# A change to a kernel

A Trainium2 kernel in raw Bass. Each change is traced through the code before it is run; then its result is given, and at the end why.

## The inputs

From the reference program:

~~~python
kernel_name = 'mk_perceiver_d1_seqx_r4_138c11'
~~~

The reference program's inputs, by name, type and shape:

~~~text
x: float32 [32, 64, 256]
ctx_1024: float32 [32, 1601, 256]
L0_xattn_Wq: float32 [256, 256]
L0_xattn_bq: float32 [256]
L0_xattn_Wk: float32 [256, 256]
L0_xattn_bk: float32 [256]
L0_xattn_Wv: float32 [256, 256]
L0_xattn_bv: float32 [256]
L0_xattn_Wp: float32 [256, 256]
L0_xattn_bp: float32 [256]
L0_attn_attn_circuit_params: float32 [16, 16]
L0_attn_ffn_circuit_params: float32 [16]
L0_attn_w1: float32 [1024, 16]
L0_attn_b1: float32 [1024]
L0_attn_w2: float32 [256, 1024]
L0_attn_b2: float32 [256]
L0_attn_gamma1: float32 [256]
L0_attn_beta1: float32 [256]
L0_attn_gamma2: float32 [256]
L0_attn_beta2: float32 [256]
L0_ffn_sg: float32 [704, 256]
L0_ffn_su: float32 [704, 256]
L0_ffn_sd: float32 [256, 704]
L0_ffn_rg: float32 [7, 704, 256]
L0_ffn_ru: float32 [7, 704, 256]
L0_ffn_rd: float32 [7, 256, 704]
L0_ffn_wr: float32 [7, 256]
L0_ffn_rb: float32 [7]
~~~

## The kernel

This version passes the check below. Parts that the changes do not touch are left out, as marked.

~~~python
import numpy as np
from contextlib import ExitStack
import concourse.bass as bass
from concourse import mybir
F32 = mybir.dt.float32
F32R = mybir.dt.float32r
ALU = mybir.AluOpType
ACT = mybir.ActivationFunctionType
AX = mybir.AxisListType
P = 128
B, SQ, D = 32, 64, 256
SK = 1601
H, HD = 16, 16
# ... lines 14 to 21 left out
NT = B * SQ // P
NH = NC * B
# ... lines 24 to 32 left out
HALF = PAIRS // NC
RING, TURNED = 6, 5
OWN, DIAG, EXTRA, KEPT, PARITY = slice(0, 2), slice(2, 34), slice(34, 35), slice(35, 36), (slice(36, 68), slice(68, 100))
SCALE = float(HD) ** 0.5
EPS = 1e-5
FF = 1024
FC = FF // P
E, EI = 7, 704
EC = -(-EI // P)
NEXP = E + 1
# ... lines 43 to 46 left out
BJ = BR // P
TOPK = 2
NBLK = (TOPK * TOK + E * (BR - 1)) // BR
HEAD = TOK // BR // 2
NALL = NBLK + 2 * HEAD
SLOTS = NBLK * BJ
PLACES = (1 + TOPK * NT) * P
ASIDE = 528
COMBINED_IN = {NALL - 3: range(0, 4), NALL - 2: range(4, 9), NALL - 1: range(9, NT)}
TWO_PI_PARTS = (6.28125, 2.0 * np.pi - 6.28125)
ROUND = 12582912.0
def quads(h):
    return ((1, 1), (0, 0), (0, 1), (1, 0)) if h % 2 else ((0, 0), (0, 1), (1, 0), (1, 1))
def turned_slot(h, i):
    return 4 if h % 2 and i == 0 else i
def steps_in(h):
    n = h // 2
    if h < 0:
        plan = [[(0, 4), (0, 5), (0, 6)], [(0, 7), (0, 8), (0, 9)], [(0, 10), (0, 11), (0, 12)], [(0, 13), (0, 14), (1, 0)]]
    elif h % 2 == 0:
        plan = [[(n + 1, 1)], [(n + 1, 2), (n + 1, 3)], [(n + 1, 4), (n + 1, 5)], [(n + 1, 6), (n + 1, 7), (n + 1, 8)]]
    else:
        plan = [[], [(n + 1, 9), (n + 1, 10), (n + 1, 11)], [(n + 1, 12), (n + 1, 13)], [(n + 1, 14), (n + 2, 0)]]
    return [[z for z in quarter if z[0] < B] for quarter in plan]
class Chain:
    def __init__(self, eng, sem):
        self.eng, self.sem, self.n = eng, sem, 0
    def __call__(self, ins):
        self.n += 1
        ins.then_inc(self.sem, 1)
        return self.n
    def wait(self, n=None):
        self.eng.wait_ge(self.sem, self.n if n is None else n)
def attention_and_circuit(nc, ctxT, x, wq, bq, wk, bk, wv, bv, wp, rows, ident, marks, x1_scr, x1_mv, x1_by, x1_rs, x1_ex, w1, b1, w2, wr, rb, rows_scr,
                          wgu, wd, tri, counts):
    with ExitStack() as ctx:
        sb = lambda n, s, d=F32: ctx.enter_context(nc.sbuf_tensor(n, s, d))
        ps = lambda n, s: ctx.enter_context(nc.psum_tensor(n, s, F32))
        sem = lambda n: ctx.enter_context(nc.semaphore(n))
        with ExitStack() as circuit:
            sbc = lambda n, s, d=F32: circuit.enter_context(nc.sbuf_tensor(n, s, d))
            psc = lambda n, s: circuit.enter_context(nc.psum_tensor(n, s, F32))
            x1, id_sb, row, w2_sb = sbc("f_x1", [P, NT, D]), sbc("f_id", [P, P]), sbc("f_rows", [P, 6, D]), sbc("f_w2", [P, FC, D])
            q_row, stats, mv = sbc("f_qrow", [P, 2, HD]), sbc("f_st", [P, NT, 6]), sbc("f_mv", [P, NT, 2])
# ... lines 91 to 103 stand in the diff
            ahead = ((gu_raw[:, 1], wgu[0]), (d_raw[:, 1], wd[0]), (tri_sb[:], tri), (cnt_sb[:], counts))
        raw = sb("a_raw", [P, SKP])
        wq_sb = raw[:, 0:NC * D].rearrange("p (k d) -> p k d", k=NC)
        c_hi, c_lo = sb("a_chi", [P, 2, NC, SKP], F32R), sb("a_clo", [P, 2, NC, SKP], F32R)
        w_hi, w_lo = sb("a_whi", [P, 2, NC, D], F32R), sb("a_wlo", [P, 2, NC, D], F32R)
        keys = sb("a_keys", [P, NC, QK * KG])
        v_even = sb("a_v0", [P, KT, D])
        q_all, q_own = sb("a_q", [P, NC, TOK]), sb("a_qown", [P, 2, NC, 2, SQ])
        probs = sb("a_probs", [P, RING, HALF, W])
        pT = sb("a_pT", [P, TURNED, HALF, W])
        v_odd = sb("a_v1", [P, KT, D])
        v_of = lambda n: v_odd if n % 2 else v_even
        early = probs[:].rearrange("p s j k -> p (s j k)")
        w_raw = early[:, 0:2 * NC * D].rearrange("p (w k d) -> p w k d", w=2, k=NC)
        first_ctx = early[:, 2 * NC * D:2 * NC * (D + SKP)].rearrange("p (s k c) -> p s k c", s=2, k=NC)
        unset = early[:, 2 * NC * (D + SKP):]
        rows_in = pT[:].rearrange("p s j k -> p (s j k)")
        x_sb = rows_in[:, 0:NT * D].rearrange("p (t d) -> p t d", d=D)
        rowsT = rows_in[:, NT * D:NT * D + NC * TOK].rearrange("p (k t) -> p k t", k=NC)
        rows_stats, rows_mv = sb("q_stats", [P, NT, 6]), sb("q_mv", [P, NT, 2])
        rows_vare, rows_expo, rows_rstd = sb("q_vare", [P, NT]), sb("q_expo", [P, NT]), sb("q_rstd", [P, NT])
        bq_sb = sb("q_bq", [P, NC])
        bk_sb, bv_sb = sb("a_bk", [P, NC]), sb("a_bv", [P, NC])
        wp_sb = sb("a_wp", [P, NC, D])
        bp_sb = sb("a_bp", [P, D])
        a_id_sb = sb("a_id", [P, P])
        mark = sb("a_marks", [P, 100])
        tick = sb("a_tick", [P, 1])
        nmax, lowest, bias = sb("a_nmax", [P, 2, HALF * HALF]), sb("a_low", [HALF * HALF, 2, 32]), sb("a_bias", [P, 2, HALF * HALF])
        esum, extra, sums = sb("a_esum", [P, 2, HALF, 4]), sb("a_ex", [P, HALF]), sb("a_sums", [P, 2, HALF, 4])
        sums_in = sb("a_sin", [32, HALF, 4, 32])
        inverse, o_part = sb("a_inv", [32, HALF * 4]), sb("a_op", [P, 2, 4 * SQ])
        oT = sb("a_oT", [P, NC, P])
        x_t = sb("a_x", [P, D])
        x_stats = sb("a_xst", [P, 6])
        ps_s, ps_k0, ps_m, ps_o, ps_k1 = ps("a_pss", [P, HALF, 512]), ps("a_psk", [P, 512]), ps("a_psm", [P, 512]), ps("a_pso", [P, 512]), ps("a_psl", [P, 512])
        step_bank = lambda at: ps_k1 if at % 2 else ps_k0
        x_all_loaded = [sem(f"q_xl{g}") for g in range(3)]
        wq_loaded = sem("q_w_loaded")
        stat_done, aggr_done, rows_var_done, pow_done, norm_done = (
            sem("q_stat"), sem("q_aggr"), sem("q_var"), sem("q_pow"), sem("q_norm"))
        q_rows_filled, q_rows_copied, q_filled, q_ready_all, q_owned = (
            sem("q_tf"), sem("q_tc"), sem("q_qf"), sem("q_qr"), sem("q_qo"))
        w_loaded, w_hi_done, ctx0_hi_done, ctx0_split = sem("a_wl"), sem("a_wh"), sem("a_c0"), sem("a_c0s")
        const_loaded, first_loaded, ctx_loaded, x_loaded = sem("a_cl"), sem("a_fl"), sem("a_ctxl"), sem("a_xl")
        w_split, ctx_hi_done, ctx_split, cleared, ticked = sem("a_ws"), sem("a_ch"), sem("a_cs"), sem("a_bz"), sem("a_tk")
        kv_filled, kv_copied = sem("a_kvf"), sem("a_kvc")
        s_filled, max_ready, max_turned, max_reduced, max_spread, bias_ready = (
            sem("a_sf"), sem("a_mr"), sem("a_mt"), sem("a_mre"), sem("a_ms"), sem("a_br"))
        exp_done, extra_ready, sums_ready, sums_spread, turned = sem("a_ed"), sem("a_er"), sem("a_sur"), sem("a_sus"), sem("a_tu")
        o_filled, total_filled, inverse_ready, sums_filled, o_copied, o_scaled, o_ready = (
            sem("a_of"), sem("a_tf"), sem("a_iv"), sem("a_suf"), sem("a_oc"), sem("a_os"), sem("a_or"))
        bv_laid, bv_filled, bp_ready = sem("a_bvl"), sem("a_bvf"), sem("a_bpr")
        y_filled, x1_biased, x1_ready, x1_summed, x1_free = sem("a_yf"), sem("a_xb"), sem("a_x1r"), sem("a_x1s"), sem("a_x1f")
        loaded, by_set, expo_set, zero_stored, stored, dv = sem("f_ld"), sem("f_by"), sem("f_es"), sem("f_zs"), sem("f_st"), sem("f_dv")
        GROUPS = ((0, 2), (2, 2), (4, 4), (8, 4), (12, 2), (14, 2))
        UNITS = NT // 2
        units_to = lambda g: (GROUPS[g][0] + GROUPS[g][1]) // 2
        group_of = [g for g, (_, n) in enumerate(GROUPS) for _ in range(n // 2)]
        x1_loaded = [sem(f"f_xl{g}") for g in range(len(GROUPS))]
        var_done, rstd_done, scale_set, centred = ([sem(f"f_{n}{i}") for i in range(4)] for n in ("vd", "rd", "ss", "ce"))
        rounded, reduced, zeroed, cosines = sem("f_ro"), sem("f_re"), sem("f_hz"), sem("f_co")
        w1_split, q_centred, q_angle, q_cosines, q_ready = sem("f_w1s"), sem("f_qce"), sem("f_qa"), sem("f_qc"), sem("f_qr")
        qt_filled, qt_copied, h_filled, h_copied, f_filled, f_added = sem("f_qf"), sem("f_qtc"), sem("f_hf"), sem("f_hc"), sem("f_ff"), sem("f_fa")
        x2_ready = sem("f_x2")
        xt_filled, xt_copied, l_filled, l_copied = sem("f_xf"), sem("f_xc"), sem("f_lf"), sem("f_lc")
        block = ctx.enter_context(nc.Block())
# ... lines 171 to 183 stand in the diff
            "relu.34 relu.35 relu.36 relu.37 relu.38 relu.39 relu.40 centre2.3 relu.41 relu.42 centre3.2 relu.43 relu.44 relu.45 relu.46 relu.47 centre3.3 "
            "centre2.4 copy_x.1 centre3.4 copy_x.2 copy_x.3 centre2.5 copy_x.4 copy_x.5 copy_x.6 centre3.5 copy_x.7 ")
        PE_ORDER = order(
            "weigh.0 project.0 turn_q.0 expand.0 expand.1 expand.2 expand.3 expand.4 expand.5 expand.6 expand.7 contract.0 turn_q.1 expand.8 "
            "expand.9 expand.10 expand.11 turn_q.2 expand.12 expand.13 expand.14 expand.15 expand.16 expand.17 contract.1 expand.18 expand.19 expand.20 expand.21 "
            "turn_q.3 expand.22 expand.23 expand.24 expand.25 contract.2 expand.26 expand.27 turn_q.4 expand.28 contract.3 expand.29 expand.30 turn_x.0 expand.31 "
            "turn_q.5 expand.32 contract.4 contract.5 expand.33 expand.34 expand.35 expand.36 expand.37 expand.38 expand.39 expand.40 expand.41 expand.42 "
# ... lines 191 to 197 stand in the diff
        flat = lambda z, g: z[:, tiles(g), :].rearrange("p t d -> p (t d)")
        by_head = lambda z, g: z[:, tiles(g), :].rearrange("p t (h d) -> p (t h) d", d=HD)
# ... lines 200 to 207 stand in the diff
        row_bank = lambda i: (ps_k0[:], ps_m[:], ps_o[:], ps_k1[:])[i % 4]
        @block.sync
        def _(sp):
            def load_ctx(n, k):
                sp.dma_start(raw[:], ctxT[n, :, k, :]).then_inc(ctx_loaded, 16)
            def load_x(i, tiles):
                sp.dma_start(x_sb[:, tiles, :], x[tiles].rearrange("t p d -> p t d")).then_inc(x_all_loaded[i], 16)
            load_x(0, slice(0, GT))
            for dst, src in ((a_id_sb[:], ident), (wq_sb, wq), (bq_sb[:], bq), (mark[:], marks)):
                sp.dma_start(dst, src).then_inc(wq_loaded, 16)
            load_x(1, slice(GT, 2 * GT))
            load_x(2, slice(2 * GT, NT))
            sp.dma_start(w_raw[:, 0], wk).then_inc(w_loaded, 16)
            sp.dma_start(w_raw[:, 1], wv).then_inc(w_loaded, 16)
            sp.dma_start(first_ctx[:, 0], ctxT[0]).then_inc(first_loaded, 16)
            for dst, src in ((bk_sb[:], bk), (bv_sb[:], bv), (wp_sb[:], wp), (bp_sb[:], rows[:, 0])):
                sp.dma_start(dst, src).then_inc(const_loaded, 16)
            sp.wait_ge(first_loaded, 16)
            sp.dma_start(first_ctx[:, 1], ctxT[1]).then_inc(first_loaded, 16)
            sp.wait_ge(q_filled, NC * NG)
            def period(h):
                n, k = h // 2, h % 2
                t = h // 4 - 1
                if h % 4 == 0 and t >= 0:
                    sp.wait_ge(x1_free, 16 * t + 1)
                    sp.dma_start(x_t[:], x[t]).then_inc(x_loaded, 16)
                if n + 2 < B:
                    sp.wait_ge(ctx_split, NC * (n + 1) + k)
                    load_ctx(n + 2, k)
                if h % 4 == 1 and t >= 0:
                    sp.wait_ge(x1_summed, 2 * t + 2)
                    sp.dma_start(x1_scr[t], x_t[:]).then_inc(x1_free, 16)
            for h in range(NH - 2):
                period(h)
            sp.wait_ge(kv_filled, STEPS * B)
            for dst, src in ((row[:], rows), (id_sb[:], ident), (b1_sb[:], b1), (w2_sb[:], w2), (wr_sb[:], wr), (rb_sb[:], rb)):
                sp.dma_start(dst, src).then_inc(loaded, 16)
# ... lines 245 to 248 left out
            sp.dma_start(w1_raw, w1).then_inc(loaded, 16)
# ... lines 250 to 254 left out
            sp.wait_ge(zeroed, HEADS_ZERO)
# ... lines 256 to 264 left out
        def _(pool):
# ... lines 266 to 268 left out
            def ctx_low(n, k, src):
                pool.wait_ge(ctx_hi_done, NC * (n - 1) + k + 1)
                for q in range(QK):
                    cols = slice(q * W, (q + 1) * W)
                    last = nc.gpsimd.tensor_tensor(out=c_lo[:, n % 2, k, cols], in0=src[:, cols], in1=c_hi[:, n % 2, k, cols].bitcast(F32), op=ALU.subtract)
# ... lines 274 to 280 left out
            def less_extra(h, i):
# ... lines 282 to 290 left out
                nc.gpsimd.tensor_tensor(out=sums[:, h % 2, :, 2 * e + r], in0=esum[:, h % 2, :, 2 * e + r], in1=extra[:], op=ALU.subtract).then_inc(sums_ready, 1)
            def spread_sums(h):
# ... lines 293 to 295 left out
                nc.gpsimd.tensor_tensor(out=sums_in[:].rearrange("p j q b -> p (j q) b"),
                                        in0=inverse[:].unsqueeze(2).to_broadcast([32, 4 * HALF, 32]),
                                        in1=mark[0:32, DIAG].unsqueeze(1).to_broadcast([32, 4 * HALF, 32]), op=ALU.mult).then_inc(sums_spread, 1)
            def gather(h):
                n, m = h // 2, h % 2
                b = n % 2
                pool.wait_ge(o_copied, h + 1)
                nc.gpsimd.tensor_tensor(out=o_part[:, h % 2, 0:P], in0=o_part[:, h % 2, 0:P], in1=o_part[:, h % 2, P:2 * P], op=ALU.mult).then_inc(o_scaled, 1)
                pool.wait_ge(o_scaled, h + 1)
                if h % 4 == 0 and h > 0:
                    pool.wait_ge(y_filled, h // 4)
                nc.gpsimd.tensor_tensor(out=oT[:, m, SQ * b:SQ * (b + 1)], in0=o_part[:, h % 2, 0:SQ], in1=o_part[:, h % 2, SQ:2 * SQ], op=ALU.add).then_inc(o_ready, 1)
# ... lines 308 to 327 left out
            def period(h):
                n, k = h // 2, h % 2
                if h > 1:
                    gather(h - 2)
# ... lines 332 to 364 left out
            pool.wait_ge(ctx_split, NC * (B - 1))
            pool.wait_ge(kv_filled, STEPS * (B - 1))
            for i in range(len(GROUPS) - 1):
                pool.dma_start(x1[:, tiles(i), :], x1_scr[tiles(i)].rearrange("t p d -> p t d")).then_inc(x1_loaded[i], 16)
            period(NH - 4)
            angles_by(0, slice(0, NT - 2))
            period(NH - 3)
            gather(NH - 4)
            less_extra(NH - 2, 0)
            less_extra(NH - 2, 1)
            pool.wait_ge(kv_filled, STEPS * B)
            nc.gpsimd.memset(expo[:], -0.5).then_inc(expo_set, 1)
            for i in range(0, NT // 2, 4):
                nc.gpsimd.memset(heads[:, i:i + 4, :], 0.0).then_inc(zeroed, 1)
            spread_sums(NH - 3)
            less_extra(NH - 2, 2)
            for i in range(NT // 2, NT, 4):
                nc.gpsimd.memset(heads[:, i:i + 4, :], 0.0).then_inc(zeroed, 1)
            less_extra(NH - 2, 3)
            gather(NH - 3)
            less_extra(NH - 1, 0)
            pool.wait_ge(by_set, 6)
            pool.wait_ge(x1_loaded[group_of[KNOWN_IN // 2]], 16)
            pool.wait_ge(centred[0], KNOWN_IN // 2)
            for i in range(KNOWN_IN, NT - 2):
                last = nc.gpsimd.tensor_scalar(u[:, i, :], x1[:, i, :], x1_by[:, 0, i:i + 1], x1_by[:, 1, i:i + 1], ALU.mult, ALU.add)
            last.then_inc(centred[0], 1)
            less_extra(NH - 1, 1)
            spread_sums(NH - 2)
            pool.wait_ge(s_filled, HALF * HALF * NH)
            pool.wait_ge(o_filled, NC * (B - 1))
            nc.gpsimd.memset(c[:].rearrange("p t (h d) -> p (t h) d", d=HD)[:, :, 0], 0.0).then_inc(zeroed, 1)
            less_extra(NH - 1, 2)
            less_extra(NH - 1, 3)
            gather(NH - 2)
            add_bias(NT - 1)
# ... lines 401 to 418 stand in the diff
                n = int(stage[-1])
                pool.wait_ge(var_done[n], g + 1)
                nc.gpsimd.tensor_tensor(out=rstd[:, tiles(g)], in0=vare[:, tiles(g)], in1=expo[:, tiles(g)], op=ALU.pow).then_inc(rstd_done[n], 1)
        @block.scalar
        def _(act):
            def exponentials(h, i, some=range(HALF)):
                at = HALF * h + i
                e, r = quads(h)[i]
                act.wait_ge(bias_ready, h + 1)
                for j in some:
                    z = probs[:, at % RING, j, 0:KG]
                    at_bias = HALF * i + j
                    nc.scalar.activation(z, z, ACT.Exp, bias=bias[:, h % 2, at_bias:at_bias + 1], scale=-1.0,
                                         accum_out=esum[:, h % 2, j, 2 * e + r:2 * e + r + 1]).then_inc(exp_done, 1)
            def copy_bias(h):
                act.wait_ge(max_spread, h + 1)
                nc.scalar.copy(bias[:, h % 2, :], ps_m[:, P:P + HALF * HALF]).then_inc(bias_ready, 1)
            def copy_out(h):
                act.wait_ge(o_filled, h + 1)
                act.wait_ge(sums_filled, h + 1)
                if h > 1:
                    act.wait_ge(o_ready, h - 1)
                nc.scalar.copy(o_part[:, h % 2, :], ps_o[:, 0:2 * P]).then_inc(o_copied, 1)
            def copy_steps(steps):
                for n, s in steps:
                    at = STEPS * n + s
                    act.wait_ge(kv_filled, at + 1)
                    kind, *of = order_of(n)[s]
                    if kind == "k":
                        m, q = of
                        if n > 0:
                            act.wait_ge(s_filled, HALF * HALF * (NC * (n - 1) + m + 1))
                        nc.scalar.activation(keys[:, m, q * KG:(q + 1) * KG], step_bank(at)[:, 0:KG], ACT.Identity, bias=bk_sb[:, m:m + 1]).then_inc(kv_copied, 1)
                    else:
                        t = of[0]
# ... lines 454 to 499 left out
            def period(h):
# ... lines 501 to 504 left out
                for i in ANGLES_IN.get((h, 1), ()):
# ... lines 506 to 508 left out
                for i in ANGLES_IN.get((h, 2), ()):
# ... lines 510 to 513 left out
                for i in ANGLES_IN.get((h, 3), ()):
# ... lines 515 to 529 left out
            def centre(g, n, out, src):
                act.wait_ge(scale_set[n], g + 1)
                if n == 1 and sum(GROUPS[g]) > NT // 2:
                    act.wait_ge(w1_split, 2)
                cols = slice(HD if n == 1 and g < Q_FIRST else 0, D)
# ... lines 535 to 537 left out
            for stage, g in ACT_ORDER:
# ... lines 539 to 541 left out
                elif stage == "table":
                    nc.scalar.activation(first_sin[:], x1_ex[:, 0:1], ACT.Sin)
                elif stage == "centre_q":
                    act.wait_ge(scale_set[1], g + 1)
                    for i in each(g):
                        last = nc.scalar.activation(a[:, i, 0:HD], t[:, i, 0:HD], ACT.Identity, bias=shift[:, i:i + 1], scale=rstd[:, i:i + 1])
                    last.then_inc(q_centred, 1)
                elif stage == "angle":
                    angles(units_to(g) - 1)
                elif stage == "cos":
                    act.wait_ge(reduced, units_to(g))
                    act.wait_ge(zeroed, C_ZERO)
# ... lines 554 to 556 left out
                    nc.scalar.activation(by_head(c, g)[:, :, 1:HD], by_head(t, g)[:, :, 1:HD], ACT.Sin, scale=-TWO_PI).then_inc(cosines, 1)
                elif stage == "centre1":
                    centre(g, 1, a, t)
                elif stage == "q_cos":
                    act.wait_ge(q_angle, g + 1)
                    act.wait_ge(zeroed, QC_ZERO)
                    nc.scalar.activation(q_heads[:, tiles(g), 0], qn[:, tiles(g), 0], ACT.Sin, scale=-TWO_PI)
                    nc.scalar.activation(qc[:, tiles(g), 1:HD], qn[:, tiles(g), 1:HD], ACT.Sin, scale=-TWO_PI).then_inc(q_cosines, 1)
                elif stage == "exp_table":
                    nc.scalar.activation(first_exp[:], x1_ex[:, 0:1], ACT.Exp)
                elif stage == "copy_q":
# ... lines 568 to 571 left out
                    act.wait_ge(zeroed, QT_ZERO)
                    nc.scalar.copy(qT[0:3 * HD, g % 2, 0:n * P], ps_q[:, 0:n * P]).then_inc(qt_copied, 1)
                elif stage == "relu":
# ... lines 575 to 584 left out
                elif stage == "centre2":
                    centre(g, 2, a, c)
                elif stage == "centre3":
                    centre(g, 3, a, x1)
                elif stage == "copy_x":
# ... lines 590 to 594 left out
        def _(dve):
            def take_scores(h, i):
# ... lines 597 to 600 left out
                elif at == 2:
# ... lines 602 to 616 left out
            def invert(h):
# ... lines 618 to 620 left out
                nc.vector.reciprocal(inverse[:], ps_s[0:32, 0, W:W + 4 * HALF]).then_inc(inverse_ready, 1)
            def residual(t):
# ... lines 623 to 639 left out
            def normalise_rows(g):
                dve.wait_ge(pow_done, g + 1)
                for t in range(GT * g, GT * (g + 1)):
                    nc.vector.tensor_scalar(x_sb[:, t, :], x_sb[:, t, :], rows_mv[:, t, 0:1], rows_rstd[:, t:t + 1],
                                            ALU.subtract, ALU.mult).then_inc(norm_done, 1)
            def first_low(k):
                dve.wait_ge(ctx0_hi_done, k + 1)
                nc.vector.tensor_tensor(c_lo[:, 0, k], first_ctx[:, 0, k, :], c_hi[:, 0, k].bitcast(F32), ALU.subtract).then_inc(ctx0_split, 1)
            def round_turns(i):
                dve.wait_ge(centred[0], i + 1)
                f = lambda z: z[:, unit(i), :].rearrange("p t d -> p (t d)")
                nc.vector.tensor_scalar(f(t), f(u), ROUND, None, ALU.add).then_inc(rounded, 1)
            def leave_turns(i):
                dve.wait_ge(rounded, i + 1)
                f = lambda z: z[:, unit(i), :].rearrange("p t d -> p (t d)")
                nc.vector.scalar_tensor_tensor(out=f(t), in0=f(t), scalar=ROUND, in1=f(u), op0=ALU.subtract, op1=ALU.subtract).then_inc(reduced, 1)
# ... lines 656 to 665 left out
            nc.vector.tensor_tensor(w_lo[:], w_raw, w_hi[:].bitcast(F32), ALU.subtract).then_inc(w_split, 1)
# ... lines 667 to 674 left out
            def period(h):
                for i in range(HALF):
# ... lines 677 to 685 left out
                    if i == 1 and h % 4 == 1 and h > 4:
                        residual(h // 4 - 1)
                    if i == 2 and h + 1 < NH:
                        reduce_max(h + 1)
                    if h == NH - 1:
                        for z in TURNS_IN[i]:
                            if z == 0:
                                dve.wait_ge(s_filled, HALF * HALF * NH)
                            round_turns(z)
                            leave_turns(z)
            take_scores(0, 0)
            for h in range(-1, NH):
                period(h)
            ch = Chain(dve, dv)
            affine_done = {}
            def v(ins):
                ch(ins)
                ch.wait()
            def sums(g, n, src):
                for i in each(g):
                    ch(nc.vector.bn_stats(out=stats[:, i, :], in_=src[:, i, :]))
                ch.wait()
                for i in each(g):
                    ch(nc.vector.bn_aggr(out=mv[:, i, :], in_=stats[:, i, :]))
                ch.wait()
                nc.vector.tensor_scalar(vare[:, tiles(g)], mv[:, tiles(g), 1], EPS, None, ALU.add).then_inc(var_done[n], 1)
            def shift_of(g, n):
                dve.wait_ge(rstd_done[n], g + 1)
                nc.vector.scalar_tensor_tensor(out=shift[:, tiles(g)], in0=mv[:, tiles(g), 0], scalar=-1.0, in1=rstd[:, tiles(g)],
                                               op0=ALU.mult, op1=ALU.mult).then_inc(scale_set[n], 1)
            def many(z, g, width=D):
                return z.unsqueeze(1).to_broadcast([P, GROUPS[g][1], width])
            for stage, g in DVE_ORDER:
                f = lambda z: flat(z, g)
                if stage == "inverse":
# ... lines 721 to 726 stand in the diff
                    leave_turns(units_to(g) - 1)
                elif stage == "rows":
                    dve.wait_ge(loaded, 16 * 7)
                    dve.wait_ge(sums_ready, HALF * NH)
                    ch(nc.vector.tensor_tensor(ffn_row[:], row[:, B1, :], row[:, FB, :], ALU.add))
                    ch(nc.vector.tensor_scalar(q_row[:, 0, :], row[:, G1, 0:HD], 1.0 / (2.0 * np.pi), None, ALU.mult))
                    ch(nc.vector.tensor_scalar(q_row[:, 1, :], row[:, B1, 0:HD], 1.0 / (2.0 * np.pi), 0.25, ALU.mult, ALU.add))
                    ch.wait()
                elif stage == "scan":
                    dve.wait_ge(cosines, g + 1)
                    v(nc.vector.tensor_tensor_scan(f(t), f(c), f(heads), 0.0, ALU.mult, ALU.add))
                elif stage == "residual":
                    v(nc.vector.scalar_tensor_tensor(out=f(t), in0=f(u), scalar=2.0 * np.pi, in1=f(t), op0=ALU.mult, op1=ALU.add))
                    sums(g, 1, t)
                elif stage in ("scale1", "scale2", "scale3"):
                    shift_of(g, int(stage[-1]))
                elif stage == "q_angles":
                    z = lambda y: y[:, tiles(g), :]
                    if g < Q_FIRST:
                        dve.wait_ge(q_centred, g + 1)
                    else:
                        dve.wait_ge(centred[1], g + 1)
                    v(nc.vector.tensor_tensor(z(qx), a[:, tiles(g), 0:HD], many(q_row[:, 0, :], g, HD), ALU.mult))
                    v(nc.vector.tensor_tensor(z(qx), z(qx), many(q_row[:, 1, :], g, HD), ALU.add))
                    v(nc.vector.tensor_scalar(f(qn), f(qx), ROUND, None, ALU.add))
                    nc.vector.scalar_tensor_tensor(out=f(qn), in0=f(qn), scalar=ROUND, in1=f(qx), op0=ALU.subtract, op1=ALU.subtract).then_inc(q_angle, 1)
                elif stage == "affine":
                    dve.wait_ge(centred[1], g + 1)
                    v(nc.vector.tensor_tensor(t[:, tiles(g), :], a[:, tiles(g), :], many(row[:, G1, :], g), ALU.mult))
                    affine_done[g] = ch(nc.vector.tensor_tensor(t[:, tiles(g), :], t[:, tiles(g), :], many(ffn_row[:], g), ALU.add))
                elif stage == "circuit":
                    n = GROUPS[g][1]
                    dve.wait_ge(q_cosines, g + 1)
                    v(nc.vector.tensor_tensor_scan(f(qs), f(qc), f(q_heads), 0.0, ALU.mult, ALU.add))
                    v(nc.vector.tensor_copy(qt[:, tiles(g), 0:3:2, :], qs[:, tiles(g), :].unsqueeze(2).to_broadcast([P, n, 2, HD])))
                    nc.vector.tensor_tensor(qt[:, tiles(g), 1, :], qs[:, tiles(g), :], qt[:, tiles(g), 0, :].bitcast(F32), ALU.subtract).then_inc(q_ready, 1)
                elif stage == "add":
# ... lines 764 to 767 left out
                elif stage == "sums":
                    dve.wait_ge(f_added, units_to(g))
                    sums(g, 2, c)
                elif stage == "second":
# ... lines 772 to 779 left out
            nc.vector.tensor_tensor(lg[:], ps_l[:, 0:NT * E].rearrange("p (t e) -> p t e", e=E), rb_sb[:].unsqueeze(1).to_broadcast([P, NT, E]),
                                    ALU.add).then_inc(l_copied, 1)
        @block.tensor
        def _(pe):
# ... lines 784 to 943 left out
            for stage, g in PE_ORDER:
                if stage == "weigh":
                    total(NH - 1)
                    weigh(NH - 1)
                    pe.wait_ge(loaded, 16 * 7)
                    idle_work(6)
                    spread(NH - 1)
                elif stage == "project":
                    project_out(NT - 1)
                elif stage == "turn_q":
                    t0, n = GROUPS[g]
                    if g == 0:
                        pe.wait_ge(loaded, 16 * 7)
# ... lines 957 to 962 left out
                elif stage == "expand":
# ... lines 964 to 967 left out
                    if j == 0:
                        pe.wait_ge(w1_split, 2)
# ... lines 970 to 972 left out
                    nc.tensor.matmul(ps_h[:, i % 2, 0:n * P], w1_sb[:, j * P:(j + 1) * P], qT[:, g % 2, 0:n * P], start=True, stop=True).then_inc(h_filled, 1)
                elif stage == "contract":
# ... lines 975 to 985 left out
                elif stage == "turn_x":
# ... lines 987 to 996 left out
                elif stage == "logits":
                    pe.wait_ge(xt_copied, g + 1)
                    for j in range(2):
                        i = 2 * g + j
                        for k in range(NC):
                            mm = nc.tensor.matmul(ps_l[:, i * E:(i + 1) * E], xT[:, g % 4, NC * j + k, :], wr_sb[:, k, :], start=(k == 0), stop=(k == NC - 1))
                    mm.then_inc(l_filled, 1)
    return x1, id_sb, gu_raw, d_raw, tri_sb, cnt_sb, lg
def experts(nc, out_stored, rows_scr, ys_scr, wgu, wd, acc, id_sb, gu_raw, d_raw, tri_sb, cnt_sb, lg, out):
    with ExitStack() as ctx:
        sb = lambda n, s, d=F32: ctx.enter_context(nc.sbuf_tensor(n, s, d))
        ps = lambda n, s: ctx.enter_context(nc.psum_tensor(n, s, F32))
        sem = lambda n: ctx.enter_context(nc.semaphore(n))
# ... lines 1010 to 1016 left out
        values = big[:, KT2 * P:KT2 * (P + 2 * SLOTS)].rearrange("p (c i) -> p c i", i=2 * SLOTS)
# ... lines 1018 to 1023 left out
        for kept in (gu_raw, d_raw, tri_sb, cnt_sb, lg):
# ... lines 1025 to 1028 left out
        iota, lane, dump, falling = cnt_sb[:, 0:P], cnt_sb[:, P:P + 1], cnt_sb[:, P + 1:P + 1 + SLOTS], cnt_sb[:, P + 1 + SLOTS:]
        pr, hit = sb("e_pr", [P, NT, E]), sb("e_hit", [P, NT, E])
        best, tiny = sb("e_best", [P, TOPK, NT]), sb("e_ty", [P, NT])
        top, wgt = sb("e_top", [P, TOPK, NT, E]), sb("e_wgt", [P, TOPK, NT])
        taken, ranks, going, again = (sb(f"e_{n}", [P, E, NT]) for n in ("tk", "rk", "go", "ag"))
        place, mine = sb("e_pl", [P, NT, E]), sb("e_mi", [P, TOPK, NT, E])
        nblk, first_blk, last_blk = (sb(f"e_{n}", [P, E]) for n in ("nb", "fb", "lb"))
        past, idf, ids = sb("e_past", [P, NBLK, E]), sb("e_idf", [P, NBLK + 1]), sb("e_ids", [P, NBLK + 1], I32)
        pos, high, low = (sb(f"e_{n}", [P, TOPK, NT]) for n in ("pos", "high", "low"))
        table_b, rowf, spare = (sb(f"e_{n}", [P, SLOTS]) for n in ("tb", "rf", "sp"))
        x_at, y_at = sb("e_xat", [P, SLOTS], I32), sb("e_yat", [P, SLOTS], I32)
# ... lines 1040 to 1068 left out
        def _(sp):
# ... lines 1070 to 1077 left out
            def expert_of(b):
                return sp.value_load(ids[0:1, bass.ds(b - HEAD, 1)], min_val=0, max_val=E)
# ... lines 1080 to 1113 left out
        def _(pool):
            def split_d(w, s, nth):
# ... lines 1116 to 1122 left out
                for c in range(0, EC, 2):
                    last = nc.gpsimd.tensor_tensor(out=d_lo[:, s, c:c + 2], in0=d_raw[:, s, c:c + 2], in1=d_hi[:, s, c:c + 2].bitcast(F32), op=ALU.subtract)
# ... lines 1125 to 1140 left out
            nc.gpsimd.tensor_tensor(out=values[:, :, 0:SLOTS], in0=values[:, :, SLOTS:].bitcast(F32),
                                    in1=iota[:, 1:1 + KT2].unsqueeze(2).to_broadcast([P, KT2, SLOTS]), op=ALU.mult).then_inc(high_values, 1)
# ... lines 1143 to 1155 left out
        def _(dve):
# ... lines 1157 to 1160 left out
            def split_rows(b, s):
                dve.wait_ge(x_hi_done, b + 1)
                nc.vector.tensor_tensor(x_lo[:, s].rearrange("p k r -> p (k r)"), ps_x[:, s, :],
                                        x_hi[:, s].rearrange("p k r -> p (k r)").bitcast(F32), ALU.subtract).then_inc(x_split, 1)
            def split_gu(w, s, z):
                dve.wait_ge(gu_hi_done, 2 * w + z + 1)
                cols = HALVES[z]
                nc.vector.tensor_tensor(gu_lo[:, s, :, cols], gu_raw[:, s, :, cols], gu_hi[:, s, :, cols].bitcast(F32),
                                        ALU.subtract).then_inc(gu_split, 1)
# ... lines 1170 to 1175 left out
            def split_h(b, s, c):
                i = EC * b + c
                dve.wait_ge(h_hi_done, i + 1)
                if c < EC - 1:
                    nc.vector.tensor_tensor(h_lo[:, s, c, :], hidden(s, c), h_hi[:, s, c, :].bitcast(F32), ALU.subtract).then_inc(h_split, 1)
                else:
                    nc.vector.tensor_tensor(h_hi[REST:, s, c, :], hidden(s, c), h_hi[0:REST, s, c, :].bitcast(F32), ALU.subtract).then_inc(h_split, 1)
# ... lines 1183 to 1191 left out
            bt = lambda z: z.unsqueeze(2).to_broadcast([P, NT, E])
            def choose(k):
                v(nc.vector.tensor_reduce(best[:, k], pr[:], AX.X, ALU.max))
                v(nc.vector.tensor_tensor(hit[:], pr[:], bt(best[:, k]), ALU.is_equal))
                v(nc.vector.tensor_tensor(hit[:], hit[:], falling.unsqueeze(1).to_broadcast([P, NT, E]), ALU.mult))
                v(nc.vector.tensor_reduce(tiny[:], hit[:], AX.X, ALU.max))
                v(nc.vector.tensor_tensor(top[:, k], hit[:], bt(tiny[:]), ALU.is_equal))
            def logits():
                v(nc.vector.tensor_reduce(tiny[:], lg[:], AX.X, ALU.max))
                nc.vector.tensor_tensor(pr[:], lg[:], bt(tiny[:]), ALU.subtract).then_inc(exp_in, 1)
# ... lines 1202 to 1217 left out
            def plan_blocks():
                dve.wait_ge(ranks_filled, 1)
                before, counts = (ps_y[:, 0, i * D:i * D + NT * E].rearrange("p (e t) -> p e t", e=E) for i in range(2))
                v(nc.vector.tensor_tensor_scan(going[:].rearrange("p e t -> p (e t)"), again[:].rearrange("p e t -> p (e t)"),
                                               ps_y[:, 0, D:D + NT * E], 0.0, ALU.mult, ALU.add))
                v(nc.vector.tensor_tensor(ranks[:], going[:], counts, ALU.subtract))
# ... lines 1224 to 1226 left out
                v(nc.vector.tensor_scalar(nblk[:], nblk[:], ROUND, None, ALU.subtract))
                v(nc.vector.tensor_tensor_scan(last_blk[:], one_sb[:, 0:E], nblk[:], 0.0, ALU.mult, ALU.add))
                ch(nc.vector.tensor_tensor(first_blk[:], last_blk[:], nblk[:], ALU.subtract))
                v(nc.vector.tensor_tensor(past[:], last_blk[:].unsqueeze(1).to_broadcast([P, NBLK, E]),
                                          iota[:, 0:NBLK].unsqueeze(2).to_broadcast([P, NBLK, E]), ALU.is_le))
                ch(nc.vector.memset(idf[:, NBLK:NBLK + 1], 0.0))
                v(nc.vector.tensor_reduce(idf[:, 0:NBLK], past[:], AX.X, ALU.add))
                v(nc.vector.tensor_scalar(idf[:, 0:NBLK], idf[:, 0:NBLK], E - 1.0, 1.0, ALU.min, ALU.add))
                nc.vector.tensor_copy(ids[:], idf[:]).then_inc(ids_ready, 1)
            def plan_places():
                dve.wait_ge(ranks_read, 1)
                v(nc.vector.tensor_scalar(first_blk[:], first_blk[:], float(BR), None, ALU.mult))
                v(nc.vector.tensor_tensor(place[:], ranks[:].rearrange("p e t -> p t e"), first_blk[:].unsqueeze(1).to_broadcast([P, NT, E]), ALU.add))
                v(nc.vector.tensor_tensor(mine[:].rearrange("p k t e -> p k (t e)"), top[:].rearrange("p k t e -> p k (t e)"),
                                          place[:].rearrange("p t e -> p (t e)").unsqueeze(1).to_broadcast([P, TOPK, NT * E]), ALU.mult))
# ... lines 1242 to 1244 left out
                v(nc.vector.tensor_scalar(high[:], high[:], ROUND, None, ALU.subtract))
                ch(nc.vector.scalar_tensor_tensor(out=low[:], in0=high[:], scalar=-float(P), in1=pos[:], op0=ALU.mult, op1=ALU.add))
                nc.vector.tensor_tensor(values[:, :, SLOTS:], iota[:, 0:SLOTS].unsqueeze(1).to_broadcast([P, KT2, SLOTS]),
                                        high[:].rearrange("p k t -> p (k t)").unsqueeze(2).to_broadcast([P, KT2, SLOTS]), ALU.is_equal).then_inc(high_hot, 1)
# ... lines 1249 to 1254 left out
            def read_table():
                dve.wait_ge(table_split, 1)
                v(nc.vector.scalar_tensor_tensor(out=rowf[:], in0=ps_x[:, 1, 0:SLOTS], scalar=float(P), in1=table_b[:], op0=ALU.mult, op1=ALU.add))
# ... lines 1258 to 1268 left out
            def body(it):
                for s in range(2):
# ... lines 1271 to 1277 left out
                    elif b == TABLE_BLOCK + 1:
                        weights()
                    elif b == 1:
# ... lines 1281 to 1285 left out
                    elif b == 1:
# ... lines 1287 to 1293 left out
                    elif b == 1:
# ... lines 1295 to 1320 left out
        def _(act):
# ... lines 1322 to 1349 left out
            def body(it):
                for s in range(2):
# ... lines 1352 to 1356 left out
                    if b == TABLE_BLOCK:
                        act.wait_ge(table_filled, 1)
                        nc.scalar.copy(table_b[:], ps_x[:, 1, SLOTS:2 * SLOTS]).then_inc(table_split, 1)
                    gate(b, s, 2)
                    split_h(b, s, 1)
                    if b == 1:
                        act.wait_ge(high_values, 1)
                        nc.scalar.activation(values[:, :, SLOTS:], values[:, :, SLOTS:].bitcast(F32), ACT.Identity, scale=lane).then_inc(value_ready, 1)
# ... lines 1365 to 1386 left out
        def _(pe):
# ... lines 1388 to 1419 left out
            def down(b, s):
# ... lines 1421 to 1423 left out
                elif shared(b - 2):
# ... lines 1425 to 1428 left out
                for j in range(BJ):
                    for c in range(EC):
                        if j == 0:
                            pe.wait_ge(h_split, EC * b + c + 1)
                        out, rows = ps_y[:, s, j * D:(j + 1) * D], slice(j * P, (j + 1) * P)
                        if c < EC - 1:
                            three(out, [z[:, s, c, rows] for z in (h_hi, h_lo)], [z[:, w, c, :] for z in (d_hi, d_lo)], c == 0, False)
                        else:
                            nc.tensor.matmul(out, h_hi[:, s, c, rows], d_lo[:, w, c, :], start=False, stop=False)
                            mm = nc.tensor.matmul(out, h_hi[:, s, c, rows], d_hi[:, w, c, :], start=False, stop=True)
# ... lines 1439 to 1457 left out
            def rank_sums():
                pe.wait_ge(taken_ready, 1)
                for i, within in enumerate((tri_sb, one_sb)):
                    mm = nc.tensor.matmul(ps_y[:, 0, i * D:i * D + NT * E], within[:], taken[:].rearrange("p e t -> p (e t)"), start=True, stop=True)
                mm.then_inc(ranks_filled, 1)
            def fill_table():
                pe.wait_ge(low_hot_ready, 4)
                pe.wait_ge(value_ready, 1)
                for c in range(KT2):
                    mm = nc.tensor.matmul(ps_x[:, 1, 0:2 * SLOTS], low_hot[:, c, :], values[:, c, :], start=(c == 0), stop=(c == KT2 - 1))
# ... lines 1468 to 1472 left out
def build(nc, ins, out):
# ... lines 1474 to 1476 left out
    rows_scr, ys_scr = scratch("rows_scr", [PLACES, D]), scratch("ys_scr", [PLACES + SLOTS * P, D])
    with nc.semaphore("out_stored") as out_stored, nc.sbuf_tensor("x1_mv", [P, NT, 2], F32) as x1_mv, nc.sbuf_tensor("x1_by", [P, 2, NT], F32) as x1_by, \
         nc.sbuf_tensor("x1_rs", [P, NT], F32) as x1_rs, nc.sbuf_tensor("x1_ex", [P, NT], F32) as x1_ex:
        kept = attention_and_circuit(nc, ins["ctxT"], ins["x"], ins["wq"], ins["bq"], ins["wk"], ins["bk"], ins["wv"], ins["bv"], ins["wp"],
                              ins["rows"], ins["ident"], ins["marks"], x1_scr, x1_mv, x1_by, x1_rs, x1_ex, ins["w1"], ins["b1"], ins["w2"], ins["wr"], ins["rb"],
                              rows_scr, ins["wgu"], ins["wd"], ins["tri"], ins["counts"])
        experts(nc, out_stored, rows_scr, ys_scr, ins["wgu"], ins["wd"], *kept, out)
def kernel(**inputs):
# ... lines 1485 to 1502 left out
    data = {
# ... lines 1504 to 1509 left out
        "rows": wide(np.stack([a["L0_xattn_bp"], a["L0_attn_gamma1"], a["L0_attn_beta1"], a["L0_attn_b2"],
                               a["L0_attn_gamma2"], a["L0_attn_beta2"]])),
        "w1": np.tile(a["L0_attn_w1"].T, (3, 1)), "b1": a["L0_attn_b1"].reshape(FC, P).T, "w2": chunked(a["L0_attn_w2"].T),
# ... lines 1513 to 1515 left out
        "counts": np.concatenate([wide(np.arange(P, dtype=np.float32)), np.arange(P, dtype=np.float32)[:, None],
                                  PLACES + P * np.arange(SLOTS, dtype=np.float32) + np.arange(P, dtype=np.float32)[:, None],
                                  wide(E + 1 - np.arange(E, dtype=np.float32))], axis=1),
        "ident": np.eye(P, dtype=np.float32),
        "marks": np.concatenate([(at // HD % 2)[:, None] == np.arange(2), (at % 32)[:, None] == np.arange(32), (at >= 32)[:, None],
# ... lines 1521 to 1531 left out
~~~

## The check

Each version is built for the chip and then run in the instruction-level simulator with its race detector on. The run must end, and the outputs must be finite and agree with the reference within bounds. A version can fail by a data race, a semaphore race, a deadlock, NaN or inf, wrong values, a read of memory that it has not written, or a refusal by the build. The simulator fills memory that was never written with NaN and refuses most reads of bytes that still belong to an earlier tile.

## Change 1, to the kernel above

~~~diff
--- before.py
+++ after.py
@@ -91,13 +91,14 @@
             vare, expo, rstd, shift = (sbc(f"f_{n}", [P, NT]) for n in ("va", "ex", "rs", "sft"))
             first_sin, first_exp = sbc("f_fs", [P, 1]), sbc("f_fe", [P, 1])
             b1_sb, wr_sb, rb_sb = sbc("f_b1", [P, FC]), sbc("f_wr", [P, NC, E]), sbc("f_rb", [P, E])
+            ffn_row, tri_sb = sbc("f_frow", [P, D]), sbc("f_tri", [P, P])
             u, heads, t, c, a = (sbc(f"f_{n}", [P, NT, D]) for n in ("u", "hd", "t", "c", "a"))
             w1_raw = a[0:3 * HD, 8:12, :].rearrange("p a b -> p (a b)")
-            ffn_row, w1_sb = sbc("f_frow", [P, D]), sbc("f_w1", [P, FF], F32R)
+            w1_sb = sbc("f_w1", [P, FF], F32R)
             qx, qn, qc, q_heads, qs = (sbc(f"f_{n}", [P, NT, HD]) for n in ("qx", "qn", "qc", "qhd", "qs"))
             qt, qT = sbc("f_qt", [P, NT, 3, HD], F32R), sbc("f_qT", [P, 2, 512], F32R)
             gu_raw, d_raw = sbc("f_gur", [P, 2, NC, 2 * EI]), sbc("f_dr", [P, 2, EC, D])
-            tri_sb, cnt_sb, lg = sbc("f_tri", [P, P]), sbc("f_cnt", [P, P + 1 + SLOTS + E]), sbc("f_logits", [P, NT, E])
+            cnt_sb, lg = sbc("f_cnt", [P, P + 1 + SLOTS + E]), sbc("f_logits", [P, NT, E])
             hT, xT = sbc("f_hT", [P, 2, FC, 512]), sbc("f_xT", [P, 4, 2 * NC, P])
             ps_h, ps_f, ps_x, ps_l, ps_q = (psc("f_psh", [P, 2, 512]), psc("f_psf", [P, 2, 512]), psc("f_psx", [P, 2, 512]),
                                             psc("f_psl", [P, 512]), psc("f_psq", [3 * HD, 512]))
@@ -171,13 +172,13 @@
         G1, B1, FB, G2, B2 = 1, 2, 3, 4, 5
         order = lambda text: [(s, int(i)) for s, i in (z.split(".") for z in text.split())]
         DVE_ORDER = order(
-            "rows.0 inverse.0 scan.0 residual.0 scan.1 scale1.0 residual.1 q_angles.0 circuit.0 scan.2 residual.2 last_rows.0 scale1.1 scale1.2 affine.0 "
+            "inverse.0 rows.0 scan.0 residual.0 turns.3 scan.1 scale1.0 q_angles.0 residual.1 turns.4 circuit.0 turns.5 scan.2 turns.6 residual.2 last_rows.0 scale1.1 scale1.2 affine.0 "
             "q_angles.1 scan.3 circuit.1 q_angles.2 scan.4 circuit.2 residual.3 residual.4 add.0 scale1.3 sums.0 scale1.4 round.5 reduce.5 q_angles.3 q_angles.4 "
             "scan.5 circuit.3 residual.5 scale2.0 affine.1 affine.2 circuit.4 add.1 affine.3 affine.4 add.2 scale1.5 second.0 q_angles.5 sums.1 circuit.5 scale3.0 "
             "affine.5 add.3 sums.2 scale2.1 second.1 scale2.2 add.4 scale3.1 second.2 add.5 sums.3 scale3.2 scale2.3 second.3 add.6 sums.4 scale3.3 scale2.4 "
             "second.4 add.7 scale3.4 sums.5 scale2.5 second.5 scale3.5 ")
         ACT_ORDER = order(
-            "out.0 table.0 cos.0 cos.1 cos.2 cos.3 centre_q.0 centre1.0 cos.4 q_cos.0 copy_q.0 relu.0 relu.1 relu.2 relu.3 relu.4 relu.5 relu.6 "
+            "table.0 cos.0 cos.1 out.0 cos.2 centre_q.0 centre1.0 q_cos.0 cos.3 copy_q.0 cos.4 relu.0 relu.1 relu.2 relu.3 relu.4 relu.5 relu.6 "
             "relu.7 centre_q.1 centre1.1 centre1.2 q_cos.1 angle.5 copy_q.1 q_cos.2 relu.8 relu.9 relu.10 relu.11 copy_q.2 relu.12 relu.13 relu.14 relu.15 relu.16 "
             "relu.17 centre1.3 centre1.4 cos.5 q_cos.3 relu.18 relu.19 relu.20 relu.21 copy_q.3 relu.22 relu.23 relu.24 relu.25 q_cos.4 centre2.0 relu.26 relu.27 "
             "relu.28 copy_q.4 centre1.5 q_cos.5 exp_table.0 centre3.0 relu.29 relu.30 relu.31 copy_q.5 relu.32 copy_x.0 centre2.1 centre2.2 centre3.1 relu.33 "
@@ -191,7 +192,7 @@
             "contract.6 expand.43 expand.44 expand.45 expand.46 expand.47 logits.0 contract.7 turn_x.1 turn_x.2 logits.1 turn_x.3 logits.2 turn_x.4 logits.3 "
             "turn_x.5 turn_x.6 logits.4 logits.5 logits.6 turn_x.7 logits.7 ")
         POOL_ORDER = order(
-            "pow1.0 pow1.1 pow1.2 by.0 pow1.3 pow1.4 pow2.0 pow1.5 pow3.0 pow2.1 pow2.2 pow3.1 pow3.2 pow2.3 pow3.3 pow2.4 pow3.4 pow2.5 pow3.5 ")
+            "pow1.0 w1.0 pow1.1 pow1.2 by.0 pow1.3 pow1.4 pow2.0 pow1.5 pow3.0 pow2.1 pow2.2 pow3.1 pow3.2 pow2.3 pow3.3 pow2.4 pow3.4 pow2.5 pow3.5 ")
         tiles = lambda g: slice(GROUPS[g][0], sum(GROUPS[g]))
         each = lambda g: range(GROUPS[g][0], sum(GROUPS[g]))
         unit = lambda i: slice(2 * i, 2 * i + 2)
@@ -200,8 +201,8 @@
         CONSTS = 4
         Q_FIRST = 2
         HEADS_ZERO, C_ZERO, W1_ZERO, QHEADS_ZERO, QC_ZERO, QT_ZERO = 4, 5, 6, 7, 8, 9
-        ANGLES_IN = {(NH - 2, 1): (0, 1), (NH - 2, 2): (2,), (NH - 2, 3): (3,), (NH - 1, 1): (4,), (NH - 1, 2): (5,)}
-        TURNS_IN = {0: (0,), 1: (1,), 2: (2,), 3: (3, 4, 5, 6)}
+        ANGLES_IN = {(NH - 3, 1): (0,), (NH - 3, 2): (1, 2), (NH - 3, 3): (3,), (NH - 2, 1): (4,), (NH - 2, 2): (5,)}
+        TURNS_IN = {0: (0,), 1: (1,), 2: (2,), 3: ()}
         KNOWN_IN = 12
         TWO_PI = float(np.nextafter(np.float32(2.0 * np.pi), np.float32(0.0)))
         tokens = lambda g: slice(g * 512, (g + 1) * 512)
@@ -401,18 +402,22 @@
             spread_sums(NH - 1)
             pool.wait_ge(turned, HALF * NH)
             nc.gpsimd.memset(w1_sb[:].bitcast(F32), 0.0).then_inc(zeroed, 1)
-            gather(NH - 1)
             nc.gpsimd.memset(q_heads[:], 0.0).then_inc(zeroed, 1)
             nc.gpsimd.memset(qc[:, :, 0], 0.0).then_inc(zeroed, 1)
             nc.gpsimd.memset(qT[:].bitcast(F32), 0.0).then_inc(zeroed, 1)
-            pool.wait_ge(loaded, 16 * 7)
-            pool.wait_ge(zeroed, W1_ZERO)
-            nc.gpsimd.tensor_copy(w1_sb[0:3 * HD, :], w1_raw).then_inc(w1_split, 1)
-            pool.wait_ge(w1_split, 1)
-            nc.gpsimd.tensor_tensor(out=w1_sb[2 * HD:3 * HD, :], in0=w1_raw[2 * HD:, :], in1=w1_sb[2 * HD:3 * HD, :].bitcast(F32), op=ALU.subtract).then_inc(w1_split, 1)
-            pool.wait_ge(w1_split, 2)
+            gather(NH - 1)
+            def split_w1():
+                pool.wait_ge(loaded, 16 * 7)
+                pool.wait_ge(zeroed, W1_ZERO)
+                nc.gpsimd.tensor_copy(w1_sb[0:3 * HD, :], w1_raw).then_inc(w1_split, 1)
+                pool.wait_ge(w1_split, 1)
+                nc.gpsimd.tensor_tensor(out=w1_sb[2 * HD:3 * HD, :], in0=w1_raw[2 * HD:, :], in1=w1_sb[2 * HD:3 * HD, :].bitcast(F32), op=ALU.subtract).then_inc(w1_split, 1)
+                pool.wait_ge(w1_split, 2)
             pool.wait_ge(expo_set, 2)
             for stage, g in POOL_ORDER:
+                if stage == "w1":
+                    split_w1()
+                    continue
                 if stage == "by":
                     angles_by(1, slice(NT - 2, NT))
                     continue
@@ -721,6 +726,9 @@
                     invert(NH - 1)
                 elif stage == "last_rows":
                     residual(NT - 1)
+                elif stage == "turns":
+                    round_turns(g)
+                    leave_turns(g)
                 elif stage == "round":
                     round_turns(units_to(g) - 1)
                 elif stage == "reduce":
~~~

### Trace

1. Hunks in order.
   - Allocation: `ffn_row, tri_sb` move ahead of `u, heads, t, c, a`; `w1_sb` and `cnt_sb, lg` are declared without them.
   - `DVE_ORDER`: `inverse.0` goes first, and `turns.3` to `turns.6` are added. Semaphores: `centred[0]`, `rounded`, `reduced`.
   - `ACT_ORDER`: `table`, `cos.0`, `cos.1` come before `out.0`; `cos.3` and `cos.4` come later.
   - `POOL_ORDER`: gains `w1.0` after `pow1.0`.
   - `ANGLES_IN` starts one period earlier; `TURNS_IN[3]` becomes empty.
   - Pool tail: three memsets precede `gather(NH - 1)`, and the w1 split becomes `split_w1()`.
   - DVE dispatch: a `turns` branch.

2. Addresses, counted from the start of the circuit stack, in bytes per partition, taking W = 416, KG = 401, KT = 13, HALF = 4 (inferred from unseen constants). x1 16384, id 512, rows 6144, w2 8192 and the small tensors end at about 32252. Before, u was 32252..48636. Now `ffn_row` (1024) and `tri_sb` (512) sit at about 32252..33788, with u at about 33788..50172, heads to about 66556, t to 82940, c to 99324, a to 115708, w1_sb to 119804. `gu_raw` and `d_raw` move up 512, and `cnt_sb` stays. Attention side, over the same bytes: raw 0..6656, c_hi to 33280, c_lo to 59904, w_hi/w_lo to 68096, keys to 80928, v_even to 94240, q_all to 110624, q_own to 112672, probs to 152608, then pT.

3. Does u now collide with live context, as angles start in period 61? Unit i is 33788 + 2048i. Units 0..5 end at 46076, inside c_lo slot 0 (33280..46592), which holds batch 30. `steps_in(59)` fills the last steps of batch 30. Pool issues the x1 loads only after `pool.wait_ge(kv_filled, STEPS * (B - 1))`. The ACT code of `angles` is left out, but x1 is its input, so a wait on `x1_loaded` carries that order. Before, unit 0 touched the tail of c_hi slot 1, so the shift is what makes the earlier start possible. Unit 6 crosses into slot 1, but the Pool loop that writes it follows `pool.wait_ge(kv_filled, STEPS * B)`.

4. Can ACT at (61, 1) block on `by_set` for ever? `angles_by(0, slice(0, NT - 2))` stands between Pool's `period(NH - 4)` and `period(NH - 3)`. Pool's period 60 needs exponentials of period 60, which ACT issues before its period 61. Tiles 0..13 have residuals by h = 57 (`residual(h // 4 - 1)` = 13). No cycle in the printed lines.

5. Turns. t units 0..2 at 66556..72700 cover w_lo and keys; `dve.wait_ge(s_filled, HALF * HALF * NH)` still guards z = 0. Units 3..6 end at about 80892, near the end of keys. Rounding order is 0, 1, 2 in period 63, then 3, 4, 5, 6, then `round.5` for unit 7: `rounded` and `reduced` count in order. `cos.2` needs `reduced` 4, and `turns.3` precedes `scan.1`; `cos.3` needs 6, and `turns.5` precedes `scan.2`, which needs `cosines` 3. `cos.4` needs 7, from `turns.6`, before `scan.4`. No DVE stage waits on a cosine that needs a later turn.

6. `cos.0` before `out.0`: it waits `C_ZERO` = 5. The fifth memset comes before `less_extra(NH - 1, 2)` and needs neither `out.0` nor `gather(NH - 1)`. c lies over v_even and q_all, and Pool waited for `o_filled` 62 and all scores. `inverse.0` leading `rows.0` removes DVE's wait on `loaded` from before it. Nothing closes a cycle.

7. Memsets moved ahead of `gather(NH - 1)`: the counts stay w1 6, q_heads 7, qc 8, qT 9. All lie in probs slots 0..2, after `pool.wait_ge(turned, HALF * NH)`. `split_w1` waits `loaded` and `W1_ZERO`; `expand` waits `w1_split` 2, as does `centre` for groups above tile 8. `pow1.0` needs `var_done[1]` from `residual.0`, which needs no w1. No cycle.

8. `w1_raw` is a's tiles 8..11: now 107516..111612, which reaches the last tokens of q_all and slot 0 of q_own. Before, it ended at about 110076, close to batch 30's tokens of k = 1 (110112). SP waits for `kv_filled` in full, and lines 245 to 248 before the load are left out. Whether they wait for scores cannot be read, so a possible race stays open here.

9. `tri_sb` outlives the circuit. `build` passes `*kept` to `experts`, where `tri_sb` is the stationary operand in `rank_sums`. The stack that owns it has closed, so its bytes are free to `experts`' own allocations. Before, gu_raw, d_raw, tri_sb, cnt_sb, lg were one consecutive run from about 131580 up, in exactly the order of `for kept in (gu_raw, d_raw, tri_sb, cnt_sb, lg):`. Now tri_sb lies at about 33276..33788, far below the run, with the other four consecutive.

10. What lies there in `experts`? x1 and id keep the first 16896 bytes. gu_hi and gu_lo alone take about 45 KB, d_hi and d_lo about 24 KB, with `big`, x and h splits besides. About 115 KB lies below gu_raw, so a hole at 33 KB is unlikely to stand empty. The loop over `kept` (its body, lines 1025 to 1028, is left out) may re-reserve those tensors at their old addresses or check overlap, and then it stops the build; or perhaps nothing checks and an early write there replaces tri before `rank_sums`. A loop that steps around an arbitrary address would survive. Its position, before the small allocations, suits a consecutive run.

11. Weighing. The semaphore order and u's new place hold. The weakest access is `tri_sb` read in `experts` from low memory; next is `w1_raw` over q_own. The printed lines do not close the former, and the loop over `kept` looks like the guard that would refuse at build, met before any run. Forecast: the build refuses, with a pass left possible if that loop places around any address.

Verdict before the run: the build refuses it (chance of passing: 45 in 100).

### Result

The version passed the check. It also gave the right result on a Trainium2 chip.

## Why change 1 passed

A near version failed with a data race:

~~~text
RaceCondition: Single-core race (core 0)
READ(a_chi) without proper synchronization with prior op WRITE(f_u) which is Activation instruction #1605, but this READ is only synchronized with Activation instructions through #1595.
Prior Instruction I-6008 : ACT Activation wait:S[f_xl0]>=16 out=[dt.float32@f_u_set:[[4096, 128], [1, 256]]] in=[dt.float32@f_x1_set:[[4096, 128], [1, 256]], dt.float32@x1_by_set+16:[[32, 128], [1, 1]], dt.float32@x1_by_set:[[32, 128], [1, 1]], 0] func=ActivationFunctionType.Identity 
[cut]
~~~

From that version to this one:

~~~diff
--- before.py
+++ after.py
@@ -92,11 +92,12 @@
             first_sin, first_exp = sbc("f_fs", [P, 1]), sbc("f_fe", [P, 1])
             b1_sb, wr_sb, rb_sb = sbc("f_b1", [P, FC]), sbc("f_wr", [P, NC, E]), sbc("f_rb", [P, E])
+            ffn_row, tri_sb = sbc("f_frow", [P, D]), sbc("f_tri", [P, P])
             u, heads, t, c, a = (sbc(f"f_{n}", [P, NT, D]) for n in ("u", "hd", "t", "c", "a"))
             w1_raw = a[0:3 * HD, 8:12, :].rearrange("p a b -> p (a b)")
-            ffn_row, w1_sb = sbc("f_frow", [P, D]), sbc("f_w1", [P, FF], F32R)
+            w1_sb = sbc("f_w1", [P, FF], F32R)
             qx, qn, qc, q_heads, qs = (sbc(f"f_{n}", [P, NT, HD]) for n in ("qx", "qn", "qc", "qhd", "qs"))
             qt, qT = sbc("f_qt", [P, NT, 3, HD], F32R), sbc("f_qT", [P, 2, 512], F32R)
             gu_raw, d_raw = sbc("f_gur", [P, 2, NC, 2 * EI]), sbc("f_dr", [P, 2, EC, D])
-            tri_sb, cnt_sb, lg = sbc("f_tri", [P, P]), sbc("f_cnt", [P, P + 1 + SLOTS + E]), sbc("f_logits", [P, NT, E])
+            cnt_sb, lg = sbc("f_cnt", [P, P + 1 + SLOTS + E]), sbc("f_logits", [P, NT, E])
             hT, xT = sbc("f_hT", [P, 2, FC, 512]), sbc("f_xT", [P, 4, 2 * NC, P])
             ps_h, ps_f, ps_x, ps_l, ps_q = (psc("f_psh", [P, 2, 512]), psc("f_psf", [P, 2, 512]), psc("f_psx", [P, 2, 512]),
@@ -201,5 +202,5 @@
         Q_FIRST = 2
         HEADS_ZERO, C_ZERO, W1_ZERO, QHEADS_ZERO, QC_ZERO, QT_ZERO = 4, 5, 6, 7, 8, 9
-        ANGLES_IN = {(NH - 3, 2): (0,), (NH - 3, 3): (1,), (NH - 2, 1): (2,), (NH - 2, 2): (3,), (NH - 2, 3): (4, 5)}
+        ANGLES_IN = {(NH - 3, 1): (0,), (NH - 3, 2): (1, 2), (NH - 3, 3): (3,), (NH - 2, 1): (4,), (NH - 2, 2): (5,)}
         TURNS_IN = {0: (0,), 1: (1,), 2: (2,), 3: ()}
         KNOWN_IN = 12
~~~

The place most easily broken is `u` over live context. `ANGLES_IN` now has ACT write units 0 to 3 in period 61, while `steps_in(60)` and `steps_in(61)` give the fills (31,1) to (31,14). Batch 31 is odd, so its high part is `c_hi` slot 1, bytes 19968 to 33280 (sizes inferred, padding ignored).

In the near version `u` began at about 32252. Tile 0, at about 32252 to 33276, lay almost wholly in that slot. The message shows this: ACT writes `f_u` at offset 0 in an instruction whose printed wait is `S[f_xl0]>=16`, and a read of `a_chi` is not ordered with it. The reader's engine is cut; likely a TensorE fill of batch 31.

`ffn_row, tri_sb = sbc("f_frow", [P, D]), sbc("f_tri", [P, P])` before `u` adds 1536 bytes, so `u` starts at about 33788. About 1,000 were needed; `ffn_row` gives 1024 of the 1536. The other hunk does not protect: the passing order starts earlier, at `(NH - 3, 1)` instead of `(NH - 3, 2)`.

Units 0 to 5 now end at 46076, inside `c_lo` slot 0 (to 46592), batch 30's, whose fills precede the x1 loads through `pool.wait_ge(kv_filled, STEPS * (B - 1))`.

The starting kernel kept the old address but began at `(NH - 2, 1)`, after batch 31's last fill. The rule is the code's overlay plus the race check in the message.

The trace in hindsight. Step 3 found the deciding overlap and closed it; its numbers recount correctly with padding ignored. Step 9's addresses and order are right; steps 10 and 11 went wrong. Step 10 says "a hole at 33 KB is unlikely to stand empty" and treats `for kept in (gu_raw, d_raw, tri_sb, cnt_sb, lg):` as needing one consecutive run. No printed line asks for adjacency. The loop takes each tensor by itself, `tri_sb` is still returned and passed in `*kept`, and the old layout already kept tensors far above the base, with `big` allocated in `experts` before that loop. The loop's body is left out; the pass shows that the kernel works with the new place of `tri_sb`. Step 11 ranks a pass below a build refusal without evidence.

The second suspicion, step 8's `w1_raw` reaching 111612 over `q_all` and `q_own`, has correct arithmetic with padding ignored. The passing version has that overlap, and the run reported no race there.

To carry over. When writes into an overlaid buffer are started earlier, add up the byte range of the part written in that period against the regions still being read, and check that any shift of the buffer moves that part clear of them, to the last bytes, or that a wait orders its writes after those reads.
